# A change to a kernel

A Trainium2 kernel in raw Bass. Each change is traced through the code before it is run; then its result is given, and at the end why.

## The inputs

From the reference program:

~~~python
kernel_name = 'mk_conv_seq_d2_conv_nchw192_9d1003'
~~~

The reference program's inputs, by name, type and shape:

~~~text
x: float32 [4, 192, 128, 128]
L0_conv_g1: float32 [192]
L0_conv_b1: float32 [192]
L0_conv_w_qkv: float32 [576, 192, 1, 1]
L0_conv_w_dw: float32 [576, 1, 3, 3]
L0_conv_temp: float32 [6, 1, 1]
L0_conv_w_head: float32 [6, 6, 3, 3]
L0_conv_w_proj: float32 [192, 192, 1, 1]
L0_conv_g2: float32 [192]
L0_conv_b2: float32 [192]
L0_conv_w_fc1: float32 [384, 192]
L0_conv_b_fc1: float32 [384]
L0_conv_w_fc2: float32 [192, 384]
L0_conv_b_fc2: float32 [192]
L0_conv_w_sa: float32 [1, 192, 3, 3]
L0_conv_b_sa: float32 [1]
L1_conv_ln_w: float32 [192]
L1_conv_ln_b: float32 [192]
L1_conv_in_proj_w: float32 [384, 192]
L1_conv_conv_w: float32 [192, 1, 3, 3]
L1_conv_conv_b: float32 [192]
L1_conv_x_proj_w: float32 [4, 20, 192]
L1_conv_dt_proj_w: float32 [4, 192, 12]
L1_conv_dt_proj_b: float32 [4, 192]
L1_conv_A_log: float32 [4, 192, 4]
L1_conv_Ds: float32 [4, 192]
L1_conv_out_norm_w: float32 [192]
L1_conv_out_norm_b: float32 [192]
L1_conv_out_proj_w: float32 [192, 192]
~~~

## The kernel

This version passes the check below. Parts that the changes do not touch are left out, as marked.

~~~python
import concourse.bass as bass
from concourse import mybir
from contextlib import ExitStack
import numpy as np
FP32 = mybir.dt.float32
BF16 = mybir.dt.bfloat16
ALU = mybir.AluOpType
ACT = mybir.ActivationFunctionType
AXX = mybir.AxisListType.X
B, C, HH, WW = 4, 192, 128, 128
L = HH * WW
P = 96
# ... lines 13 to 50 left out
def attention_statistics(nc, d):
    with ExitStack() as ctx:
# ... lines 53 to 62 left out
        PRODS = 6
        mean_w = sb("mean_w", [P, P])
        ones = sb("ones", [P, P])
        ident = sb("ident", [P, P])
# ... lines 67 to 148 left out
        loads = [(ident, d["ident"][0:P, 0:P]), (ln_gb, d["ln1_gb"]), (wqkv, d["wqkv"]), (wdw, d["wdw"]),
# ... lines 150 to 209 left out
        def _(pool):
# ... lines 211 to 221 left out
            def clear(rows):
                z = zeros[:, None, None, :].to_broadcast(rows.shape)
                nc.gpsimd.tensor_tensor(rows, z, z, ALU.add).then_inc(zeros_ready, 1)
            def sum_x(k):
                pool.wait_ge(x_loaded[k.p], (k.pairs + 1) * DMA)
                pool.wait_ge(mu_ready, k.q)
                nc.gpsimd.tensor_tensor(x_sum[:], x_in[k.p][:, 0], x_in[k.p][:, 1], ALU.add).then_inc(x_summed, 1)
            def sum_squares(k):
                pool.wait_ge(sq_ready, k.q + 1)
                pool.wait_ge(var_ready, k.q)
                nc.gpsimd.tensor_tensor(sq_sum[:], sq[:, 0], sq[:, 1], ALU.add).then_inc(sq_summed, 1)
# ... lines 233 to 236 left out
            def add(k, half, t):
                out = vc[k.p][:, 1] if half else qc[:]
                n = half * 9 + t
                if t == 1:
# ... lines 241 to 245 left out
                    first = prod[(n - 1) % PRODS][:]
                else:
                    pool.wait_ge(prod_ready, k.c * PTAPS + n + 1)
                    pool.wait_ge(add_seq, k.c * PSUMS + half * 8 + t - 1)
                    first = out
                nc.gpsimd.tensor_tensor(out, first, prod[n % PRODS][:], ALU.add).then_inc(add_seq, 1)
            def step(k):
# ... lines 253 to 259 left out
                if k.back(3).is_convolved:
                    add(k.back(3), 0, 1)
                if k.back(1).is_real:
                    sum_squares(k.back(1))
                if k.back(3).is_convolved:
                    for t in range(2, 9):
                        add(k.back(3), 0, t)
                    for t in range(1, 9):
                        add(k.back(3), 1, t)
            image_loop(pool, step, LATE, start)
        @block.vector
        def _(dve):
            dve.wait_ge(w_loaded, DMA * len(loads))
            for t in range(9):
                nc.vector.tensor_scalar(qdiag[:, t, :], ident[:], wdw[:, 0, t:t + 1], None, ALU.mult)
            for dx in range(3):
                nc.vector.tensor_tensor(head_w[:, :, 3 * dx:3 * dx + 3, :], head_w[:, :, 3 * dx:3 * dx + 3, :],
                                        head_mask[:], ALU.mult).then_inc(v_prep, 1)
            dve.wait_ge(v_prep, 3)
            hw = head_w[:].rearrange("p h (x y) c -> p h x y c", x=3)
            for h in range(2):
                nc.vector.tensor_tensor(head_conv[:, h], hw[:, h, :, 0, :], hw[:, h, :, 1, :], ALU.add).then_inc(v_prep, 1)
            dve.wait_ge(v_prep, 5)
            for h in range(2):
                last = nc.vector.tensor_tensor(head_conv[:, h], head_conv[:, h], hw[:, h, :, 2, :], ALU.add)
            last.then_inc(w_ready, 1)
            dve.wait_ge(w_ready, 2)
            def conv(k, tiles, op0):
                done = k.c * VTAPS + op0
                for t, (dy, dx) in enumerate(TAPS):
                    for h, (src, out) in enumerate(tiles):
                        window = raw[k.p][:, src, dy:dy + ROWS, dx:dx + WW]
                        w = wdw[:, src, t:t + 1]
                        if t == 0:
                            ins = nc.vector.tensor_scalar(out, window, w, None, ALU.mult)
                        else:
                            dve.wait_ge(conv_seq, done + len(tiles) * (t - 1) + h + 1)
                            ins = nc.vector.scalar_tensor_tensor(out, window, w, out, ALU.mult, ALU.add)
                        ins.then_inc(conv_seq, 1)
# ... lines 299 to 310 left out
            def normalize(k):
# ... lines 312 to 314 left out
                nc.vector.tensor_tensor(xc[k.p][:], xc[k.p][:], r, ALU.mult).then_inc(xr_done, 1)
# ... lines 316 to 319 left out
                for h in range(2):
                    last = nc.vector.tensor_scalar(x1[k.p][:, h], xc[k.p][:, h], ln_gb[:, h, 0:1], ln_gb[:, h, 1:2],
                                                   ALU.mult, ALU.add)
# ... lines 323 to 333 left out
            def end(b):
                n = [0]
                def link(ins):
                    n[0] += 1
                    ins.then_inc(fin_v, 1)
# ... lines 339 to 342 left out
                eye = ident[:].unsqueeze(1).broadcast_to([P, 2, P])
                nc.vector.tensor_tensor(dk[:], gram_ps[:, :, 2 * P:3 * P], eye, ALU.mult).then_inc(fin_v, 1)
                n[0] = 1
                dq_done = link(nc.vector.tensor_tensor(dq[:], gram_ps[:, :, 0:P], eye, ALU.mult))
# ... lines 347 to 364 left out
                for h in range(2):
                    last = nc.vector.tensor_scalar(gs[:, h], gs[:, h], nqs[:, h:h + 1], temp[:, h:h + 1],
                                                   ALU.mult, ALU.mult)
                k = link(last)
                after(k)
                k = link(nc.vector.tensor_tensor(s_pad[:, :, 1:HD + 1], gs[:], nks[:], ALU.mult))
# ... lines 371 to 373 left out
                link(nc.vector.tensor_scalar(mx[:], mx[:], -1.0, None, ALU.mult))
# ... lines 375 to 377 left out
                for h in range(2):
                    for j in range(3):
                        r = slice(32 * j, 32 * j + 32)
                        last = nc.vector.tensor_scalar(attn_bd[r, h, r], ex[r, h], sm[r, h:h + 1], None, ALU.mult)
# ... lines 382 to 388 left out
        def _(act):
# ... lines 390 to 400 left out
            def rows_above(k):
# ... lines 402 to 408 left out
                nc.scalar.copy(raw[k.p][:, :, 0:2, 1:WW + 1],
# ... lines 410 to 414 left out
            def take_qkv(k, tiles):
                for t in tiles:
                    act.wait_ge(qkv_ready, k.q * 6 + t + 1)
                    nc.scalar.copy(raw[k.p][:, t, 2:ROWS + 2, 1:WW + 1],
# ... lines 419 to 422 left out
            def take_q(k, i):
                act.wait_ge(gram_done, k.c)
                act.wait_ge(qt_ready, k.c * 2 + i + 1)
                nc.scalar.copy(qkt[:, 2 * i:2 * i + 2, :, 0, :], qt_ps[i][:]).then_inc(qt_evac, 1)
            def take_k(k, i):
                act.wait_ge(kt_ready, k.c * 2 + i + 1)
                nc.scalar.copy(qkt[:, 2 * i:2 * i + 2, :, 1, :], kt_ps[:]).then_inc(kt_evac, 1)
            def product(k, n):
# ... lines 431 to 433 left out
                added = lambda m: m // 9 * 8 + max(m % 9, 1)
                if n >= PRODS:
                    act.wait_ge(add_seq, k.c * PSUMS + added(n - PRODS))
                elif k.is_first:
                    act.wait_ge(add_seq, k.c * PSUMS)
                else:
                    act.wait_ge(add_seq, k.c * PSUMS - PSUMS + added(n + 18 - PRODS))
# ... lines 441 to 494 left out
        def _(pe):
            pe.wait_ge(w_ready, 2)
            pe.wait_ge(w_loaded, DMA * len(loads))
            def q_conv(k, i):
# ... lines 499 to 505 left out
                for r in range(2):
                    last = nc.tensor.transpose(qt_ps[i][:, r, 1], qc[:, 2 * i + r], ident[:])
                last.then_inc(qt_ready, 1)
            def k_transpose(k, i):
                pe.wait_ge(conv_seq, k.c * VTAPS + 18)
                pe.wait_ge(kt_evac, k.c * 2 + i)
                for r in range(2):
                    for h in range(2):
                        last = nc.tensor.transpose(kt_ps[:, r, h], kc[:, h, 2 * i + r], ident[:])
# ... lines 515 to 574 left out
def attention_and_mlp(nc, d):
    with ExitStack() as ctx:
# ... lines 577 to 611 left out
        y_ps = [ps(f"y_ps{p}", [P, NPX]) for p in range(2)]
# ... lines 613 to 668 left out
        def _(sp):
# ... lines 670 to 691 left out
            def place(b, s, first):
                if isinstance(s, int) and s < 0:
                    return None if first else (b - 1, s + CHUNKS)
# ... lines 695 to 697 left out
            def step(b, s, p, first, last):
                store_x2(b, s, p)
                if not (last and isinstance(s, int) and s + 2 >= CHUNKS):
                    load(*place(b, s + 2, first), p)
                at = place(b, s - 3, first)
                if at:
                    store_taps(*at, 1 - p)
                at = place(b, s - 2, first)
                if at:
                    store_y(*at, p)
            def image(b, first=False, last=False):
                sp.wait_ge(o_ready, b * CHUNKS)
                sp.dma_start(mt[:], d["mt"][b]).then_inc(mt_loaded, DMA)
                for s in range(4):
                    step(b, s, s % 2, first, last)
                with sp.Fori(2, CHUNKS // 2 - 1) as j:
                    for p in range(2):
                        step(b, j * 2 + p, p, first, last)
                for s in (CHUNKS - 2, CHUNKS - 1):
                    step(b, s, s % 2, first, last)
            for p in range(2):
                load(0, p, p, waits=False)
            image(0, first=True)
# ... lines 721 to 733 left out
        def _(pool):
# ... lines 735 to 738 left out
            def sum_squares(k):
                pool.wait_ge(sq_ready, k.q + 1)
                pool.wait_ge(var_ready, k.q)
                nc.gpsimd.tensor_tensor(sq_sum[:], sq[:, 0], sq[:, 1], ALU.add).then_inc(sq_summed, 1)
            def sum_x2(k):
                pool.wait_ge(x2_ready, k.q + 1)
                pool.wait_ge(mu_ready, k.q)
                nc.gpsimd.tensor_tensor(x2_sum[:], x2[k.p][:, 0], x2[k.p][:, 1], ALU.add).then_inc(x2_summed, 1)
# ... lines 747 to 753 left out
        def _(dve):
# ... lines 755 to 761 left out
            def add_x1(k):
# ... lines 763 to 766 left out
                nc.vector.tensor_tensor(x2[k.p][:], x1[k.p][:], o_ps[:], ALU.add).then_inc(x2_ready, 1)
            def normalize(k):
# ... lines 769 to 771 left out
                nc.vector.tensor_tensor(xn[k.p][:], xn[k.p][:], r, ALU.mult).then_inc(xr_done, 1)
# ... lines 773 to 775 left out
                for h in range(2):
                    last = nc.vector.tensor_scalar(xg[k.p][:, h], xn[k.p][:, h], ln_gb[:, h, 0:1], ln_gb[:, h, 1:2],
                                                   ALU.mult, ALU.add)
# ... lines 779 to 794 left out
        def _(act):
# ... lines 796 to 812 left out
            def gelu_y(k):
# ... lines 814 to 816 left out
                for h in range(2):
                    act.wait_ge(y_ready, k.q * 2 + h + 1)
                    nc.scalar.activation(y[k.p][:, h], y_ps[h][:], ACT.Gelu, bias=b2[:, h:h + 1]).then_inc(y_gelu, 1)
# ... lines 820 to 833 left out
        def _(pe):
# ... lines 835 to 860 left out
            def fc2(k, h):
                pe.wait_ge(h_gelu, k.q * 3 + 3)
                pe.wait_ge(y_gelu, k.q * 2)
                for t in range(3):
                    last = nc.tensor.matmul(y_ps[h][:], w2[:, t, P * h:P * h + P], hid[:, t], start=(t == 0), stop=(t == 2))
# ... lines 866 to 890 left out
DIRS, RANK, STATES = 4, 12, 4
NDT, NBC = DIRS * RANK, DIRS * 2 * STATES
def gate_and_scan_inputs(nc, d):
    with ExitStack() as ctx:
# ... lines 895 to 1039 left out
        def _(pool):
# ... lines 1041 to 1049 left out
            def clear(rows):
                z = zeros[:, None, None, :].to_broadcast(rows.shape)
                nc.gpsimd.tensor_tensor(rows, z, z, ALU.add).then_inc(zeros_ready, 1)
            def add_last_tap(k):
                pool.wait_ge(prod_ready, k.c + 1)
                pool.wait_ge(conv_seq, k.c * VTAPS + VTAPS)
                nc.gpsimd.tensor_tensor(acc[k.p][:], acc[k.p][:], prod[k.p][:], ALU.add).then_inc(tail_added, 1)
            def sum_squares(k):
                pool.wait_ge(sq_ready, k.q + 1)
                pool.wait_ge(var_ready, k.q)
                nc.gpsimd.tensor_tensor(sq_sum[:], sq[:, 0], sq[:, 1], ALU.add).then_inc(sq_summed, 1)
            def times_gate(k):
# ... lines 1062 to 1064 left out
                nc.gpsimd.tensor_tensor(y[k.p][:], y[k.p][:], g, ALU.mult).then_inc(gated, 1)
            def add_gated(k):
                pool.wait_ge(x4_stored[k.p], k.pairs * DMA)
                pool.wait_ge(gated, k.q + 1)
                nc.gpsimd.tensor_tensor(x4[k.p][:], x2[k.p][:], y[k.p][:], ALU.add).then_inc(x4_ready, 1)
                pool.wait_ge(x4_ready, k.q + 1)
                pool.wait_ge(mu_ready, k.q)
                nc.gpsimd.tensor_tensor(x4_sum[:], x4[k.p][:, 0], x4[k.p][:, 1], ALU.add).then_inc(x4_summed, 1)
# ... lines 1073 to 1092 left out
        def _(dve):
# ... lines 1094 to 1097 left out
            for h in range(2):
                last = nc.vector.tensor_scalar(w_in[:, h], w_in[:, h], ln_gb[:, h, 0:1], None, ALU.mult)
            last.then_inc(w_folded, 1)
            def conv(k, lo, hi):
# ... lines 1102 to 1104 left out
                for i in range(lo, hi):
# ... lines 1106 to 1108 left out
                    if t == 0:
                        ins = nc.vector.tensor_scalar(acc[k.p][:, h], window, w, None, ALU.mult)
                    else:
                        dve.wait_ge(conv_seq, k.c * VTAPS + i - 1)
                        ins = nc.vector.scalar_tensor_tensor(acc[k.p][:, h], window, w, acc[k.p][:, h], ALU.mult, ALU.add)
                    ins.then_inc(conv_seq, 1)
# ... lines 1115 to 1120 left out
            def normalize(k):
# ... lines 1122 to 1128 left out
                nc.vector.tensor_tensor(xg[k.p][:], xn[k.p][:], r, ALU.mult).then_inc(xg_ready, 1)
# ... lines 1130 to 1141 left out
        def _(act):
# ... lines 1143 to 1161 left out
            def rows_above(k):
# ... lines 1163 to 1168 left out
                nc.scalar.copy(raw[k.p][:, :, 0:2, 1:WW + 1],
# ... lines 1170 to 1202 left out
            def take_xd(k):
                act.wait_ge(xd_ready, k.c + 1)
                act.wait_ge(u_stored[k.p], k.c_pairs * U_DMAS * DMA)
                nc.scalar.copy(xd[k.p][:], xd_ps[0:NDT + NBC, :]).then_inc(xd_evac, 1)
# ... lines 1207 to 1288 left out
def split_and_turn(nc, d):
    with ExitStack() as ctx:
# ... lines 1291 to 1326 left out
        def _(sp):
            for g in range(2):
                for e in range(2):
                    at = 64 * g + 32 * e
                    sp.dma_start(rows[at:at + 32, :], by_order[g, e]).then_inc(loaded, DMA)
            for e in range(2):
                at = B * RANK * e
                sp.dma_start(dts[at:at + B * RANK, :], dt_order[e]).then_inc(dt_loaded, DMA)
            def step(n, p, j):
# ... lines 1336 to 1339 left out
                for g in range(2):
                    for e in range(2):
                        at = 64 * g + 32 * e
                        for k in range(3):
                            dst = d["bcs"][2 * e + g].rearrange("q (k r) n -> k q r n", k=3)[k]
                            sp.dma_start(dst[:, :, px], parts[p][at:at + 32, k, :]).then_inc(stored[p], DMA)
                sp.wait_ge(turned[p], j + 1)
                for e in range(2):
                    at = B * RANK * e
                    sp.dma_start(dt_order[e][:, px], dtt[p][at:at + B * RANK, :]).then_inc(dt_stored[p], DMA)
# ... lines 1350 to 1362 left out
        def _(act):
            act.wait_ge(loaded, 4 * DMA)
            def step(n, p, j):
                act.wait_ge(rested[p], j)
                nc.scalar.copy(flat[p][0:64, :], rows[0:64, bass.ds(n * SPLIT, SPLIT)]).then_inc(by_row[p], 1)
                act.wait_ge(rested[p], j + 1)
                act.wait_ge(stored[p], j * STORES * DMA)
                nc.scalar.copy(parts[p][:, 1, :], rest[p][:]).then_inc(middle[p], 1)
# ... lines 1371 to 1381 left out
                nc.vector.tensor_copy(parts[p][:, 0, :], flat[p][:]).then_inc(high[p], 1)
                dve.wait_ge(high[p], j + 1)
                dve.wait_ge(low[p], j)
                dve.wait_ge(middle[p], j)
                nc.vector.tensor_tensor(rest[p][:], flat[p][:], parts[p][:, 0, :], ALU.subtract).then_inc(rested[p], 1)
                dve.wait_ge(middle[p], j + 1)
                dve.wait_ge(rested[p], j + 1)
                nc.vector.tensor_tensor(parts[p][:, 2, :], rest[p][:], parts[p][:, 1, :], ALU.subtract).then_inc(low[p], 1)
            steps(dve, step)
UNIT = 512
UNITS = L // UNIT
GROUPS = UNITS // 4
TILES = B * C // 128
ORDER = [(0, False, False), (1, True, False), (3, True, True), (2, False, True)]
EXP_CAP = 2.0 ** 63
LOG_MAX = 88.72283
TINY = 2.0 ** -22
RATE_MAX = 2.0 ** 120
DT_MIN = 2.0 ** -113
def selective_scans(nc, d):
    with ExitStack() as ctx:
        def sb(name, shape, dt=FP32):
            return ctx.enter_context(nc.sbuf_tensor("d_" + name, shape, dt))
        def ps(name, shape):
            return ctx.enter_context(nc.psum_tensor("d_" + name, shape, FP32))
        sems = []
        ctx.callback(nc.all_engine_barrier)
        ctx.callback(nc.clear_and_free_semaphores, sems)
        def sem(name):
            sems.append(nc.alloc_semaphore("d_" + name))
            return sems[-1]
        def two(name):
            return [sem(f"{name}{p}") for p in range(2)]
        u = sb("u", [128, L])
        y = sb("y", [128, L])
        ident = sb("ident", [128, 128])
        sel = sb("sel", [6 * 2 * STATES, 2 * STATES, 128], BF16)
        w_dt = sb("w_dt", [2 * RANK, DIRS, 128])
        dt_bias = sb("dt_bias", [128, DIRS])
        a_log = sb("a_log", [128, DIRS * STATES])
        a = sb("a", [128, DIRS * STATES])
        skip = sb("skip", [128, DIRS])
        skip_sum = sb("skip_sum", [128, 1])
        zero = sb("zero", [128, 2])
        dts = [sb(f"dts{h}", [2 * RANK, 2 * UNIT]) for h in range(2)]
        bcs = [sb(f"bcs{h}", [6 * 2 * STATES, 2 * UNIT], BF16) for h in range(2)]
        ex = [sb(f"ex{p}", [128, UNIT]) for p in range(2)]
        dt = [sb(f"dt{p}", [128, UNIT]) for p in range(2)]
        du = [sb(f"du{p}", [128, UNIT]) for p in range(2)]
        da = [sb(f"da{p}", [128, STATES, UNIT]) for p in range(2)]
        h = [sb(f"h{p}", [128, STATES, UNIT]) for p in range(2)]
        hc = [sb(f"hc{p}", [128, STATES, UNIT]) for p in range(2)]
        sel32 = hc[0][0:6 * 2 * STATES, 0:2].rearrange("p a (b c) -> p (a b) c", c=128)
        raw_ps = ps("raw_ps", [128, UNIT])
        b_ps = [ps(f"b_ps{n}", [128, UNIT]) for n in range(STATES)]
        c_ps = [ps(f"c_ps{p}", [128, UNIT]) for p in range(2)]
        y_ps = ps("y_ps", [128, UNIT])
        const_ready = sem("const_ready")
        ident_loaded = sem("ident_loaded")
        w_loaded = sem("w_loaded")
        u_begun = sem("u_begun")
        u_loaded = sem("u_loaded")
        a_capped = sem("a_capped")
        sel_ready = sem("sel_ready")
        a_exp = sem("a_exp")
        a_ready = sem("a_ready")
        y_stored = sem("y_stored")
        xd_loaded = two("xd_loaded")
        raw_ready = two("raw_ready")
        e_ready = two("e_ready")
        clipped = two("clipped")
        ln_ready = two("ln_ready")
        dt_max = two("dt_max")
        dt_ready = two("dt_ready")
        du_ready = two("du_ready")
        da_ready = two("da_ready")
        b_ready = two("b_ready")
        dbu_ready = two("dbu_ready")
        scanned = two("scanned")
        c_ready = two("c_ready")
# ... lines 1462 to 1467 stand in the diff
        yv = d["ys"].rearrange("b c n -> (b c) n")
        class Unit:
            def __init__(self, t, o, j, i):
                self.t, self.o, self.j, self.i, self.p = t, o, j, i, i % 2
                self.first = isinstance(j, int) and j == 0 and i == 0
                self.direction, self.columns, self.reverse = ORDER[o]
                self.n = (t * len(ORDER) + o) * HALF + j * 2 + i // 2
                self.k = j * -4 + (UNITS - 1 - i) if self.reverse else j * 4 + i
                self.groups = (t * len(ORDER) + o) * GROUPS + j
                self.very_first = self.first and o == 0
            def following(self):
                if self.i < 3:
                    return Unit(self.t, self.o, self.j, self.i + 1)
                if isinstance(self.j, int) and self.j == GROUPS - 1:
                    return Unit(self.t, self.o + 1, 0, 0) if self.o + 1 < len(ORDER) else None
                return Unit(self.t, self.o, self.j + 1, 0)
            def loaded(self, x):
                at = (1 - self.p if self.reverse else self.p) * UNIT
                return x[self.i // 2][:, at:at + UNIT]
            def states(self, k):
                return self.n * STATES + k
            def before(self, k):
                if self.very_first:
                    return self.n * STATES
                return self.n * STATES + (k if self.p else k - STATES)
            def where(self, x):
# ... lines 1494 to 1499 stand in the diff
                return x[:, ::-1] if self.reverse else x
        def units(eng, body, start, end):
            with eng.Fori(0, PAIRS) as pair:
                with eng.Fori(0, TILES // PAIRS) as third:
                    t = pair * (TILES // PAIRS) + third
                    start(t, pair, third)
                    last = None
                    for o in range(len(ORDER)):
                        def group(j, before, after):
                            own = [before, *(Unit(t, o, j, i) for i in range(4)), after]
                            for i in range(4):
                                body(*own[i:i + 3])
                            return own[4]
                        group(0, last, Unit(t, o, 1, 0))
                        with eng.Fori(1, GROUPS - 1) as j:
                            group(j, Unit(t, o, j - 1, 3), Unit(t, o, j + 1, 0))
                        last = group(GROUPS - 1, Unit(t, o, GROUPS - 2, 3),
                                     Unit(t, o + 1, 0, 0) if o + 1 < len(ORDER) else None)
                    end(t, last)
        block = ctx.enter_context(nc.Block())
        @block.sync
        def _(sp):
            sp.dma_start(ident[:], d["ident"]).then_inc(ident_loaded, DMA)
# ... lines 1523 to 1530 stand in the diff
                    sp.dma_start(skip[:], d["skip"][third]).then_inc(w_loaded, DMA)
                    sp.dma_start(sel32, d["sel"][third]).then_inc(w_loaded, DMA)
# ... lines 1533 to 1539 stand in the diff
                        k = x.k if x.reverse else j * 4 + 2 * half
                        px = bass.ds(k * UNIT, 2 * UNIT)
                        if not (o == 0 and isinstance(j, int) and j == 0):
                            sp.wait_ge(c_ready[1], x.states(0) - STATES)
                        src = d["dts"][x.direction, bass.ds(pair * 2, 2), :, px]
                        sp.dma_start(dts[half][:], src.rearrange("i r n -> (i r) n")).then_inc(xd_loaded[half], DMA)
                        sp.dma_start(bcs[half][:], d["bcs"][x.direction, pair, :, px]).then_inc(xd_loaded[half], DMA)
                    for o in range(len(ORDER)):
                        stores = o == len(ORDER) - 1
                        for half in range(2):
                            load(o, 0, half)
                        if o == 0:
                            for at in range(U_CUT, L, U_CUT):
                                sp.dma_start(u[:, at:at + U_CUT],
                                             uv[bass.ds(t * 128, 128), at:at + U_CUT]).then_inc(u_loaded, DMA)
                        with sp.Fori(1, GROUPS) as j:
                            for half in range(2):
                                load(o, j, half)
                                if stores:
                                    store(Unit(t, o, j - 1, 2 * half))
                                    store(Unit(t, o, j - 1, 2 * half + 1))
                        if stores:
                            for i in range(4):
                                store(Unit(t, o, GROUPS - 1, i))
            sp.wait_ge(y_stored, TILES * UNITS * DMA)
        @block.gpsimd
        def _(pool):
            nc.gpsimd.memset(zero[:, 0:1], 0.0)
            nc.gpsimd.memset(zero[:, 1:2], 1.0).then_inc(const_ready, 1)
            def start(t, pair, third):
                pool.wait_ge(u_begun, (t + 1) * DMA)
                times_u(Unit(t, 0, 0, 0))
            def times_u(x):
                pool.wait_ge(dt_ready[x.p], x.n + 1)
                pool.wait_ge(dbu_ready[x.p], x.states(0))
                nc.gpsimd.tensor_tensor(x.shaped(du[x.p][:]), x.shaped(dt[x.p][:]), x.where(u),
                                        ALU.mult).then_inc(du_ready[x.p], 1)
            def times_c(x, n):
                pool.wait_ge(scanned[x.p], x.states(n + 1))
                pool.wait_ge(cs_ready[x.p], x.states(n + 1))
                nc.gpsimd.tensor_tensor(hc[x.p][:, n], h[x.p][:, n], hc[x.p][:, n], ALU.mult).then_inc(hc_ready[x.p], 1)
            def body(before, x, after):
                times_c(x, 0)
                times_c(x, 1)
                if x.o == 0 and x.i == 3 and isinstance(x.j, int) and x.j == 0:
                    pool.wait_ge(u_loaded, (x.t + 1) * 3 * DMA)
                if after:
                    times_u(after)
                times_c(x, 2)
                times_c(x, 3)
            units(pool, body, start, lambda t, last: None)
        @block.vector
        def _(dve):
            dve.wait_ge(const_ready, 1)
            def clip(x):
                dve.wait_ge(e_ready[x.p], x.n + 1)
                nc.vector.tensor_scalar(ex[x.p][:], ex[x.p][:], EXP_CAP, DT_MIN, ALU.min, ALU.max).then_inc(clipped[x.p], 1)
            def softplus(x):
                dve.wait_ge(ln_ready[x.p], x.n + 1)
                o = x.direction
                nc.vector.scalar_tensor_tensor(dt[x.p][:], raw_ps[:], dt_bias[:, o:o + 1], dt[x.p][:],
                                               ALU.add, ALU.max).then_inc(dt_max[x.p], 1)
            def softplus_tiny(x):
                dve.wait_ge(dt_max[x.p], x.n + 1)
                nc.vector.scalar_tensor_tensor(dt[x.p][:], dt[x.p][:], TINY, ex[x.p][:],
                                               ALU.max, ALU.min).then_inc(dt_ready[x.p], 1)
            def times_b(x, n):
                dve.wait_ge(b_ready[x.p], x.states(n + 1))
                dve.wait_ge(du_ready[x.p], x.n + 1)
                nc.vector.tensor_tensor(b_ps[n][:], b_ps[n][:], du[x.p][:], ALU.mult).then_inc(dbu_ready[x.p], 1)
            def scan(x, n):
                dve.wait_ge(dbu_ready[x.p], x.states(n + 1))
                dve.wait_ge(da_ready[x.p], x.states(n + 1))
                dve.wait_ge(hc_ready[x.p], x.states(0))
                initial = 0.0
                if not x.first:
                    dve.wait_ge(scanned[1 - x.p], x.before(n + 1))
                    end = 0 if x.reverse else UNIT - 1
# ... lines 1618 to 1634 stand in the diff
                dve.wait_ge(y_stored, t * UNITS * DMA)
                nc.vector.tensor_scalar(a_log[:], a_log[:], LOG_MAX, None, ALU.min).then_inc(a_capped, 1)
                nc.vector.tensor_copy(sel[:], sel32).then_inc(sel_ready, 1)
                nc.vector.reduce_sum(skip_sum[:], skip[:], axis=AXX)
                dve.wait_ge(a_exp, t + 1)
                nc.vector.tensor_scalar(a[:], a[:], RATE_MAX, -1.0, ALU.min, ALU.mult).then_inc(a_ready, 1)
                dve.wait_ge(a_ready, t + 1)
                x = Unit(t, 0, 0, 0)
                clip(x)
                softplus(x)
                softplus_tiny(x)
            def body(before, x, after):
                if x.o == 0 and x.i == 3 and isinstance(x.j, int) and x.j == 0:
                    dve.wait_ge(u_loaded, (x.t + 1) * 3 * DMA)
                times_b(x, 0)
                times_b(x, 1)
                scan(x, 0)
                if after:
                    clip(after)
                scan(x, 1)
                times_b(x, 2)
                times_b(x, 3)
                if after:
                    softplus(after)
# ... lines 1659 to 1667 stand in the diff
            nc.scalar.preload_act_table_set("natural_log_exp_and_others")
            def e_of(x):
                act.wait_ge(raw_ready[x.p], x.n + 1)
                act.wait_ge(dt_ready[x.p], x.n)
                o = x.direction
                nc.scalar.activation(ex[x.p][:], raw_ps[:], ACT.Exp, bias=dt_bias[:, o:o + 1]).then_inc(e_ready[x.p], 1)
            def ln_of(x):
                act.wait_ge(clipped[x.p], x.n + 1)
                act.wait_ge(du_ready[x.p], x.n)
                act.wait_ge(da_ready[x.p], x.states(0))
                nc.scalar.activation(dt[x.p][:], ex[x.p][:], ACT.Ln, bias=zero[:, 1:2]).then_inc(ln_ready[x.p], 1)
            def decay(x, n):
                act.wait_ge(dt_ready[x.p], x.n + 1)
                act.wait_ge(scanned[x.p], x.states(0))
                o = x.direction * STATES + n
                nc.scalar.activation(da[x.p][:, n], dt[x.p][:], ACT.Exp, scale=a[:, o:o + 1],
                                     bias=zero[:, 0:1]).then_inc(da_ready[x.p], 1)
            def copy_c(x, n):
# ... lines 1686 to 1691 stand in the diff
                nc.scalar.activation(a[:], a_log[:], ACT.Exp, bias=zero[:, 0:1]).then_inc(a_exp, 1)
                act.wait_ge(a_ready, t + 1)
                x = Unit(t, 0, 0, 0)
                e_of(x)
                ln_of(x)
            def body(before, x, after):
                if after:
                    e_of(after)
                decay(x, 0)
                decay(x, 1)
                copy_c(x, 0)
                if after:
# ... lines 1704 to 1713 stand in the diff
            def raw_dt(x):
                pe.wait_ge(xd_loaded[x.i // 2], (x.groups + 1) * 2 * DMA)
                pe.wait_ge(dt_max[1 - x.p], x.n if x.p == 0 else x.n + 1)
                nc.tensor.matmul(raw_ps[:], w_dt[:, x.direction], x.loaded(dts), start=True,
                                 stop=True).then_inc(raw_ready[x.p], 1)
            def spread_b(x, n):
                pe.wait_ge(scanned[1 - x.p], x.before(n + 1))
                nc.tensor.matmul(b_ps[n][:], sel[:, n], x.loaded(bcs), start=True, stop=True).then_inc(b_ready[x.p], 1)
            def spread_c(x, n):
                if n < 2:
                    pe.wait_ge(cs_ready[1 - x.p], x.before(n + 3))
                else:
                    pe.wait_ge(cs_ready[x.p], x.states(n - 1))
                nc.tensor.matmul(c_ps[n % 2][:], sel[:, STATES + n], x.loaded(bcs), start=True,
# ... lines 1728 to 1736 stand in the diff
                pe.wait_ge(sel_ready, t + 1)
                x = Unit(t, 0, 0, 0)
                raw_dt(x)
                spread_b(x, 0)
                spread_b(x, 1)
                raw_dt(x.following())
            def body(before, x, after):
                spread_b(x, 2)
                spread_b(x, 3)
                spread_c(x, 0)
                spread_c(x, 1)
                if before:
                    sum_y(before, 2)
                    sum_y(before, 3)
                spread_c(x, 2)
                spread_c(x, 3)
                if after:
                    spread_b(after, 0)
                    spread_b(after, 1)
                    if after.following():
                        raw_dt(after.following())
                sum_y(x, 0)
                sum_y(x, 1)
            def end(t, last):
                sum_y(last, 2)
                sum_y(last, 3)
            units(pe, body, start, end)
def output_projection(nc, d):
    with ExitStack() as ctx:
        def sb(name, shape, dt=FP32):
            return ctx.enter_context(nc.sbuf_tensor("e_" + name, shape, dt))
        def ps(name, shape):
            return ctx.enter_context(nc.psum_tensor("e_" + name, shape, FP32))
        sems = []
        ctx.callback(nc.all_engine_barrier)
        ctx.callback(nc.clear_and_free_semaphores, sems)
        def sem(name):
            sems.append(nc.alloc_semaphore("e_" + name))
            return sems[-1]
        mean_w = sb("mean_w", [P, P])
        ln_gb = sb("ln_gb", [P, 2, 2])
        w_out = sb("w_out", [P, 2, C])
        consts = sb("consts", [P, 2])
        DEEP = 4
        y = [sb(f"y{p}", [P, 2, NPX]) for p in range(DEEP)]
        sz = [sb(f"sz{p}", [P, 2, NPX]) for p in range(DEEP)]
        x4 = [sb(f"x4{p}", [P, 2, NPX]) for p in range(DEEP)]
        yn = [sb(f"yn{p}", [P, 2, NPX]) for p in range(DEEP)]
        yz = [sb(f"yz{p}", [P, 2, NPX]) for p in range(DEEP)]
        out = [sb(f"out{p}", [P, 2, NPX]) for p in range(DEEP)]
        y_sum = sb("y_sum", [P, NPX])
        sq = sb("sq", [P, 2, NPX])
        sq_sum = sb("sq_sum", [P, NPX])
        rstd = sb("rstd", [P, 2, NPX])
        stat_ps = [ps(f"stat_ps{i}", [P, NPX]) for i in range(2)]
        o_ps = [ps(f"o_ps{p}", [P, 2, NPX]) for p in range(2)]
        w_loaded = sem("w_loaded")
        w_ready = sem("w_ready")
        y_loaded = [sem(f"y_loaded{p}") for p in range(DEEP)]
        zx_loaded = [sem(f"zx_loaded{p}") for p in range(DEEP)]
        stored = [sem(f"stored{p}") for p in range(DEEP)]
        y_summed = sem("y_summed")
        sq_summed = sem("sq_summed")
        mu_ready = sem("mu_ready")
        yc_ready = sem("yc_ready")
        sq_ready = sem("sq_ready")
        var_ready = sem("var_ready")
        ln_done = sem("ln_done")
        r_ready = sem("r_ready")
        yr_done = sem("yr_done")
        yz_ready = sem("yz_ready")
        o_ready = sem("o_ready")
        out_ready = sem("out_ready")
        TOTAL = B * CHUNKS
        loads = [(ln_gb, d["ln4_gb"]), (w_out, d["w_out"])]
        yv, zv, x4v, ov = (d[k].rearrange("b (h p) n -> b p h n", h=2) for k in ("ys", "sz", "x4", "out"))
        class Chunk:
            def __init__(self, j, i):
                self.j, self.i, self.p = j, i, i % DEEP
                self.q = DEEP * j + i
# ... lines 1817 to 1831 left out
        def _(sp):
# ... lines 1833 to 1845 left out
            def turn(b, j, i, more):
                store(b, j * DEEP + i, i)
                for load, ahead in ((load_zx, DEEP), (load_y, 2 * DEEP - 1)):
# ... lines 1849 to 1851 left out
                    elif more:
# ... lines 1853 to 1871 left out
        def _(pool):
# ... lines 1873 to 1875 left out
            def sum_y(k):
                pool.wait_ge(y_loaded[k.p], (k.turn + 1) * DMA)
                pool.wait_ge(mu_ready, k.q)
                nc.gpsimd.tensor_tensor(y_sum[:], y[k.p][:, 0], y[k.p][:, 1], ALU.add).then_inc(y_summed, 1)
            def sum_squares(k):
                pool.wait_ge(sq_ready, k.q + 1)
                pool.wait_ge(var_ready, k.q)
                nc.gpsimd.tensor_tensor(sq_sum[:], sq[:, 0], sq[:, 1], ALU.add).then_inc(sq_summed, 1)
# ... lines 1884 to 1890 left out
        def _(dve):
# ... lines 1892 to 1898 left out
            def scale(k):
                dve.wait_ge(r_ready, k.q + 1)
                dve.wait_ge(yc_ready, k.q + 1)
                for h in range(2):
                    last = nc.vector.scalar_tensor_tensor(yn[k.p][:, h], yn[k.p][:, h], ln_gb[:, h, 0:1],
                                                          rstd[:, 1, :], ALU.mult, ALU.mult)
                last.then_inc(yr_done, 1)
            def add_x4(k):
# ... lines 1907 to 1909 left out
                nc.vector.tensor_tensor(out[k.p][:], x4[k.p][:], o_ps[k.i % 2][:], ALU.add).then_inc(out_ready, 1)
            def times_z(k):
# ... lines 1912 to 1915 left out
                for h in range(2):
                    last = nc.vector.scalar_tensor_tensor(yz[k.p][:, h], yn[k.p][:, h], ln_gb[:, h, 1:2],
                                                          sz[k.p][:, h], ALU.add, ALU.mult)
# ... lines 1919 to 1950 left out
        def _(pe):
# ... lines 1952 to 1963 left out
            def mean(k):
                pe.wait_ge(y_summed, k.q + 1)
# ... lines 1966 to 1981 left out
def layout(inputs):
# ... lines 1983 to 1988 left out
    out["ident"] = np.eye(128, dtype=np.float32)
# ... lines 1990 to 2016 left out
    two = np.zeros((3, 2, 12, 4, 128), np.float32)
    for t in range(3):
        for i in range(2):
            two[t, i][:, :, img[t] == i] = w_dt[:, t][:, img[t] == i].transpose(2, 0, 1)
    out["w_dt"] = two.reshape(3, 24, 4, 128)
# ... lines 2022 to 2033 left out
def build(nc, arrays):
# ... lines 2035 to 2038 left out
    for name, shape, dt in (("x1", image, FP32), ("v", image, FP32), ("mt", [B, P, 2, C], FP32), ("x2", image, FP32),
                            ("y", image, FP32), ("planes", [B, 9 * PLANE + 3], FP32), ("x4", image, FP32),
                            ("sz", image, FP32), ("u", image, FP32), ("dts", [DIRS, B, RANK, L], FP32),
                            ("bc", [DIRS, B, 2 * STATES, L], FP32),
                            ("bcs", [DIRS, PAIRS, 6 * 2 * STATES, L], BF16), ("ys", image, FP32)):
# ... lines 2044 to 2059 left out
~~~

## The check

Each version is built for the chip and then run in the instruction-level simulator with its race detector on. The run must end, and the outputs must be finite and agree with the reference within bounds. A version can fail by a data race, a semaphore race, a deadlock, NaN or inf, wrong values, a read of memory that it has not written, or a refusal by the build. The simulator fills memory that was never written with NaN and refuses most reads of bytes that still belong to an earlier tile.

## Change 1, to the kernel above

~~~diff
--- before.py
+++ after.py
@@ -1462,6 +1462,7 @@
         cs_ready = two("cs_ready")
         hc_ready = two("hc_ready")
         y_summed = two("y_summed")
+        y_begun = two("y_begun")
         y_added = two("y_added")
         W_DMAS, HALF, U_CUT = 5, UNITS // 2, L // 4
         uv = d["u"].rearrange("b c n -> (b c) n")
@@ -1494,6 +1495,10 @@
                 if self.columns:
                     return x[:].rearrange("p (h w) -> p w h", w=WW)[:, bass.ds(self.k * (UNIT // HH), UNIT // HH), :]
                 return x[:, bass.ds(self.k * UNIT, UNIT)]
+            def begun(self, k=0):
+                return self.t * HALF + (self.j * 2 + self.i // 2 + k)
+            def added(self, k=0):
+                return (self.t * 3 + (self.o - 1)) * HALF + (self.j * 2 + self.i // 2 + k)
             def shaped(self, x):
                 return x.rearrange("p (w h) -> p w h", h=HH) if self.columns else x
             def run(self, x):
@@ -1523,8 +1528,8 @@
             with sp.Fori(0, PAIRS) as pair:
                 with sp.Fori(0, TILES // PAIRS) as third:
                     t = pair * (TILES // PAIRS) + third
-                    sp.wait_ge(y_added[1], t * len(ORDER) * HALF)
-                    sp.wait_ge(y_added[0], t * len(ORDER) * HALF)
+                    sp.wait_ge(y_added[1], t * 3 * HALF)
+                    sp.wait_ge(y_added[0], t * 3 * HALF)
                     sp.dma_start(w_dt[:], d["w_dt"][third]).then_inc(w_loaded, DMA)
                     sp.dma_start(dt_bias[:], d["dt_bias"][third]).then_inc(w_loaded, DMA)
                     sp.dma_start(a_log[:], d["a_log"][third]).then_inc(w_loaded, DMA)
@@ -1533,7 +1538,7 @@
                     sp.dma_start(u[:, 0:U_CUT], uv[bass.ds(t * 128, 128), 0:U_CUT]).then_inc(u_begun, DMA)
                     def store(x):
                         px = bass.ds(x.k * UNIT, UNIT)
-                        sp.wait_ge(y_added[x.p], x.n + 1)
+                        sp.wait_ge(y_added[x.p], x.added(1))
                         sp.dma_start(yv[bass.ds(t * 128, 128), px], y[:, px]).then_inc(y_stored, DMA)
                     def load(o, j, half):
                         x = Unit(t, o, j, 2 * half + 1)
@@ -1618,17 +1623,11 @@
                     initial = h[1 - x.p][:, n, end:end + 1]
                 nc.vector.tensor_tensor_scan(x.run(h[x.p][:, n]), x.run(da[x.p][:, n]), x.run(b_ps[n][:]), initial,
                                              ALU.mult, ALU.add).then_inc(scanned[x.p], 1)
-            def add_y(x):
-                dve.wait_ge(y_summed[x.p], x.states(STATES))
-                at, new = x.where(y), x.shaped(y_ps[:])
-                if x.first and x.o:
-                    dve.wait_ge(y_added[1], x.n)
-                    dve.wait_ge(y_added[0], x.n)
-                if x.o == 0:
-                    ins = nc.vector.scalar_tensor_tensor(at, x.where(u), skip_sum[:], new, ALU.mult, ALU.add)
-                else:
-                    ins = nc.vector.tensor_tensor(at, at, new, ALU.add)
-                ins.then_inc(y_added[x.p], 1)
+            def begin_y(x):
+                if not x.o:
+                    dve.wait_ge(y_summed[x.p], x.states(STATES))
+                    nc.vector.scalar_tensor_tensor(x.where(y), x.where(u), skip_sum[:], y_ps[:], ALU.mult,
+                                                   ALU.add).then_inc(y_begun[x.p], 1)
             def start(t, pair, third):
                 dve.wait_ge(w_loaded, (t + 1) * W_DMAS * DMA)
                 dve.wait_ge(u_begun, (t + 1) * DMA)
@@ -1659,9 +1658,9 @@
                     softplus_tiny(after)
                 scan(x, 2)
                 if before:
-                    add_y(before)
+                    begin_y(before)
                 scan(x, 3)
-            units(dve, body, start, lambda t, last: add_y(last))
+            units(dve, body, start, lambda t, last: None)
         @block.scalar
         def _(act):
             act.wait_ge(const_ready, 1)
@@ -1686,6 +1685,10 @@
                 act.wait_ge(c_ready[x.p], x.states(n + 1))
                 act.wait_ge(y_summed[x.p], x.states(0))
                 nc.scalar.copy(hc[x.p][:, n], c_ps[n % 2][:]).then_inc(cs_ready[x.p], 1)
+            def take_y(x):
+                if x.o:
+                    act.wait_ge(y_summed[x.p], x.states(STATES))
+                    nc.scalar.copy(x.where(y), x.shaped(y_ps[:])).then_inc(y_added[x.p], 1)
             def start(t, pair, third):
                 act.wait_ge(w_loaded, (t + 1) * W_DMAS * DMA)
                 act.wait_ge(a_capped, t + 1)
@@ -1704,10 +1707,12 @@
                     ln_of(after)
                 copy_c(x, 1)
                 decay(x, 2)
+                if before:
+                    take_y(before)
                 decay(x, 3)
                 copy_c(x, 2)
                 copy_c(x, 3)
-            units(act, body, start, lambda t, last: None)
+            units(act, body, start, lambda t, last: take_y(last))
         @block.tensor
         def _(pe):
             pe.wait_ge(ident_loaded, DMA)
@@ -1728,9 +1733,18 @@
                                  stop=True).then_inc(c_ready[x.p], 1)
             def sum_y(x, n):
                 if n == 0:
-                    pe.wait_ge(y_added[1 - x.p], x.n if x.p == 0 else x.n + 1)
+                    if x.o == 0 or x.o == 1 and x.first:
+                        pe.wait_ge(y_begun[1 - x.p], x.begun(x.p))
+                    else:
+                        pe.wait_ge(y_added[1 - x.p], x.added(x.p))
+                    if x.o:
+                        if x.first and x.o == 1:
+                            pe.wait_ge(y_begun[0], x.begun())
+                        elif x.first:
+                            pe.wait_ge(y_added[0], x.added())
+                        nc.tensor.matmul(y_ps[:], ident[:], x.where(y), start=True, stop=False)
                 pe.wait_ge(hc_ready[x.p], x.states(n + 1))
-                nc.tensor.matmul(y_ps[:], ident[:], hc[x.p][:, n], start=(n == 0),
+                nc.tensor.matmul(y_ps[:], ident[:], hc[x.p][:, n], start=(n == 0 and not x.o),
                                  stop=(n == STATES - 1)).then_inc(y_summed[x.p], 1)
             def start(t, pair, third):
                 pe.wait_ge(w_loaded, (t + 1) * W_DMAS * DMA)
~~~

### Trace

1. The diff, in order.
   - It adds the semaphore pair `y_begun`.
   - It adds the counters `begun(k)` and `added(k)`.
   - SP's tile-start waits become `t * 3 * HALF` on `y_added`.
   - `store` waits on `x.added(1)`.
   - DVE's `add_y` becomes `begin_y`, for pass o == 0 only: it reads y_ps and u, writes y and increments `y_begun`. The two cross-pass waits go with the old body.
   - DVE's `end` becomes empty.
   - ACT gains `take_y` for o > 0: it copies y_ps to y and increments `y_added`. It is called after `decay(x, 2)` and in `end`.
   - PE's `sum_y(x, 0)` gets new waits and, for o > 0, a matmul of `ident` with `x.where(y)` into y_ps with start=True. The hc matmul of state 0 then uses start=False there.

2. Constants. L = 16384 and UNIT = 512, so UNITS = 32, HALF = 16 and GROUPS = 8. Each pass has 16 units of each parity. Per tile, `y_begun[p]` rises by 16 (o = 0) and `y_added[p]` by 48 (o = 1, 2, 3). SP's waits at tile t, t*48, agree with that. W_DMAS is unchanged.

3. Operands of the new matmul. `ident` is [128,128] fp32 in SBUF. `x.where(y)` is [128,512], or [128,4,128] for column passes, also in SBUF. The output is 512 fp32, one bank. The column view streams w and then h, the order that `shaped` gives y_ps. The ACT copy reads PSUM and writes SBUF fp32, which is allowed. `begin_y` has one PSUM input. In pass 0 `columns` and `reverse` are False, so `y_ps[:]` needs no reshaping.

4. Accumulation. For o > 0 the ident matmul clears the bits and overwrites all 512 columns, and the four hc matmuls add. For o = 0, state 0 has start=True. y_ps is a full bank, so no other group shares the zero region. Does the missing increment on the ident matmul matter? The Trainium skill's TensorE page states that MATMULs complete in program order, so `y_summed` on the later hc matmuls covers it. ACT cannot overwrite y before PE has read it.

5. Wait values inside pass 0. At t = 0, unit i=0: `y_begun[1] >= 0`. For i=1: begun(1) = 1 on `y_begun[0]`, the preceding unit. For i=2: begun(0) = 1 on `y_begun[1]`, unit i=1. A middle trip j=3, i=0 gives 6 on parity 1, and six odd units precede it. The last, j=7, i=3, gives 14+1+1 = 16 on parity 0. All correct.

6. Wait values in passes 1 to 3. `added` at t=0, o=1, i=1 is 0+1 on parity 0, the first unit of pass 1. At o=2 first it is 16 on both parities, all of pass 1. At o=3 first it is 32 on both. `store` in pass 3, j=0, i=0 waits for 33 on parity 0, which is the take of that unit. These hold.

7. The handover from pass 0 to pass 1. Does the first unit of pass 1 wait for all of y? There j=0, i=0, o=1, and the code executes `pe.wait_ge(y_begun[1], x.begun(x.p))` and `pe.wait_ge(y_begun[0], x.begun())`. `begun` returns `self.t * HALF + (self.j * 2 + self.i // 2 + k)`, which has no term in o. At t=0 the value is 0 for both parities, whereas all of pass 0 is counted at 16. At t=1 it is 16, whereas 32 is needed. Both waits pass without covering any of this tile's pass 0.

8. Could another chain order it? Let X be unit (o=1, 0, 0) and B the last unit of pass 0. In PE's body for X, before `sum_y(X, 0)`:
   - `sum_y(B, 2)` and `sum_y(B, 3)` wait on Pool's `hc_ready`.
   - `spread_b(after, 0)` and `spread_b(after, 1)` wait for `scanned[0]` through X's states 0 and 1.
   - `raw_dt(after.following())` is unit i=2 and waits for `dt_max[1]` at its n, which is `softplus(after)`.
   - The `hc_ready` wait for X comes after the ident matmul, so it cannot help it.

   In DVE's body for X the order is: scan 0, clip, scan 1, times_b 2 and 3, `softplus(after)`, `softplus_tiny(after)`, scan 2, `begin_y(B)`, scan 3. The latest DVE event PE has observed is `softplus(after)`. `begin_y(B)` comes behind two more instructions, and scan 2 also waits for `decay(X, 2)`.

9. Consequences. PE may start the ident matmul while `begin_y(B)` has not read y_ps, so the B total is overwritten: PE write against DVE read in one bank. The same matmul reads `y[:]` by columns, touching four columns of every row. Those rows include the last four, whose 512 elements `begin_y(B)` writes. So there is a PE read of y unordered with the DVE write. For t=0, through the tensor `y`, those bytes have never been written if PE comes first.

10. Remaining places.
    - Tile change: y_ps's last reader is ACT's `take_y(last)`. PE's start waits on `w_loaded` at (t+1)*W_DMAS*DMA, and SP issues those only after both `y_added` reach t*48. Closed.
    - y rewritten by `begin_y` in tile t+1: DVE's start waits for `y_stored`. Closed.
    - Deadlock: for a unit `before` of passes 1 to 3 and the unit `x` behind it, `take_y(before)` needs `sum_y(before, 3)`, which PE issues after `spread_c(x, 1)`. That needs ACT copies of `before` only, which are already issued. PE's `sum_y(x, 0)` needs `take_y(before)`, whose predecessor `decay(x, 2)` needs only `dt_ready` and old scans. No cycle.
    - `copy_c` and `take_y` use different banks.

11. Weighing. Steps 7 to 9 leave an unordered pair on both y_ps and y at each tile's first unit of pass 1, and step 8 found no other chain that closes it. A never-written read or wrong values could follow from the same hole, but a race detector should name the unordered access first. The forecast is a data race.

Verdict before the run: it fails with a data race (chance of passing: 4 in 100).

### Result

The version read memory that it had not written, or went out of bounds.

~~~text
RuntimeError: Attempt to read data for sbuf tensor d_y (id: 136) accessed memory that's potentially conflicting with
  - t_dts (line 1292, 
~~~

## Trying a fix

Step 7 found this fault. The refused read of `d_y` (id 136) is its early PE read; the bytes last belonged to `t_dts`, named with line 1292 before the message is cut. A repair must raise both handover waits to all of pass 0; giving `begun` the pass offset does that.

~~~diff
--- before.py
+++ after.py
@@ -1497,5 +1497,5 @@
                 return x[:, bass.ds(self.k * UNIT, UNIT)]
             def begun(self, k=0):
-                return self.t * HALF + (self.j * 2 + self.i // 2 + k)
+                return (self.t + self.o) * HALF + (self.j * 2 + self.i // 2 + k)
             def added(self, k=0):
                 return (self.t * 3 + (self.o - 1)) * HALF + (self.j * 2 + self.i // 2 + k)
~~~

At the first unit of pass 1 both waits become (t + 1) * 16, so every `begin_y` of the tile precedes the read of y and the overwrite of y_ps. Values in pass 0 stay. The new risk is a deadlock, but `begin_y` of the last unit needs only `scan(x, 2)`, its `decay` and sums that PE issues earlier. A hidden fault in the later passes is the remaining doubt; their `added` counts recount correctly. Chance of passing: 91 in 100.

The patched version passed the check.

The pass bears out the handover counts as the fault; the run tests the one changed line alone, and the patched version was not run on a chip. The patch cures the fault and gives up no part of the change, only the overlap that caused the failure. The sentence that a repair must raise both handover waits asks too much: PE's `sum_y` of the last unit of pass 0 has already waited for (t + 1) * 16 on `y_begun[0]`, so raising the wait on `y_begun[1]` alone would be enough. The forecast's "needs only" is too narrow: `times_b(x, 2)`, ahead of `scan(x, 2)` on DVE, waits for Pool's `du_ready`, and the sums wait for Pool's `hc_ready`.

## Why change 1 failed

The check refuses a read of bytes still owned by an earlier tensor, and the semaphore arithmetic in the code decides whether PE can be that early. Before the change DVE was the only compute engine that touched y, beside SP's stores of it, and PE's y_ps wait used `x.n`, which counts passes. A chip would be harmed: PE can read stale y and overwrite y_ps before DVE reads it. The Trainium skill's PSUM page makes overlapping accesses to one bank and quadrant a collision.

The trace in hindsight. Steps 7 to 9 reached the cause with correct counts. Step 11 went wrong: "a race detector should name the unordered access first". That precedence was assumed. The check's own rule refuses a read of bytes that still belong to an earlier tile, and step 9 had already written that at t = 0 "those bytes have never been written if PE comes first". In tile 0 the unordered write is also the first write of those bytes through the tensor `y`, so an early PE read meets the refusal at the read itself. The printed order points that way: on DVE `begin_y` comes behind `scan(x, 2)`, which needs ACT's `decay(x, 2)`, while nothing that PE waits for before its read lies so late on either engine. The actual timing could not be fixed from the code, but the ranking should have put the read of unwritten memory first. The y_ps overwrite of step 9 is a real second fault of the same waits. The patched version does not have it, because PE then waits for (t + 1) * 16 on `y_begun[1]`, which comes after DVE's read.

To carry over. When a change computes a wait's count from loop indices, evaluate it wherever an outer index changes, such as the first unit of the next pass or tile, and compare it with the increments that the data needs. If the missing writer is the first writer of those bytes in their present tensor and the read can come first, rank a refused read of unwritten memory above a race.
